# A change to a kernel

A Trainium2 kernel in raw Bass. Each change is traced through the code before it is run; then its result is given, and at the end why.

## The inputs

From the reference program:

~~~python
kernel_name = 'mk_cond_resid_d4_seqx_r4_1e3813'
~~~

The reference program's inputs, by name, type and shape:

~~~text
x: float32 [16, 256, 256]
cond_1024: float32 [16, 256]
L0_cond_Wx: float32 [256, 256]
L0_cond_Wh: float32 [256, 256]
L0_cond_b: float32 [256]
L1_cond_Wx: float32 [256, 1024]
L1_cond_Wh: float32 [256, 1024]
L1_cond_b: float32 [1024]
L2_cond_gate_w: float32 [768, 4]
L2_cond_gate_b: float32 [4]
L2_cond_time_w: float32 [256, 8]
L2_cond_time_b: float32 [8]
L2_cond_ew1: float32 [4, 256, 1024]
L2_cond_eb1: float32 [4, 1024]
L2_cond_ew2: float32 [4, 1024, 256]
L2_cond_eb2: float32 [4, 256]
L2_cond_sw1: float32 [256, 1024]
L2_cond_sb1: float32 [1024]
L2_cond_sw2: float32 [1024, 256]
L2_cond_sb2: float32 [256]
L3_cond_base_up: float32 [256, 256]
L3_cond_base_down: float32 [256, 256]
L3_cond_ln_gamma: float32 [256]
L3_cond_ln_beta: float32 [256]
L3_cond_W1: float32 [256, 256]
L3_cond_bias1: float32 [256]
L3_cond_W2: float32 [256, 8192]
L3_cond_bias2: float32 [8192]
~~~

## The kernel

This version passes the check below. Parts that the changes do not touch are left out, as marked.

~~~python
from contextlib import ExitStack
import concourse.bass as bass
import numpy as np
from concourse import mybir
F32 = mybir.dt.float32
F16 = mybir.dt.float16
I32 = mybir.dt.int32
ALU = mybir.AluOpType
ACT = mybir.ActivationFunctionType
AX_X = mybir.AxisListType.X
P = 128
B, T, D = 16, 256, 256
# ... lines 13 to 19 stand in the diff
SHARED = E
F = 1024
M = F // P
R = 8
K3 = 3 * R
Q = 4
HI, LO = 0, 1
# ... lines 27 to 33 left out
SEGMENTS = [(0, HEAD), (HEAD, WRIST), (WRIST, T)]
IG_TILES = [0, 1, 6, 7]
F_TILES = [2, 3]
O_TILES = [4, 5]
NIG = len(IG_TILES)
TURNS = T // H
F_SLOTS, O_SLOTS = 4, 2
def build_program(nc, a, out, scratch):
    ctx = ExitStack()
    with ctx:
        def sb(name, shape, dt):
            return ctx.enter_context(nc.sbuf_tensor(name, shape, dt))
        def sem(name):
            return ctx.enter_context(nc.semaphore(name))
        X = sb("X", [P, C, B, T], F32)
        XHL = sb("XHL", [P, 2, C, B, T], F16)
        WE = sb("WE", [P, 2 * (E + 1), 2, C * F], F16)
# ... lines 51 to 61 left out
        AW1 = before_sw2[:, 2 * C * D:3 * C * D].rearrange("p (c n) -> p c n", c=C)
# ... lines 63 to 67 left out
        idf = sb("idf", [P, P], F32)
        id64 = sb("id64", [P, P], F16)
        XR = seq[:, 10240:11264].rearrange("p (h c t b) -> p h c t b", h=2, c=C, t=U)
# ... lines 71 to 80 left out
        ig = sb("ig", [P, C * B], F32)
# ... lines 82 to 103 left out
        condT = sb("condT", [P, C, B], F32)
# ... lines 105 to 108 left out
        cond = sb("cond", [B, D], F32)
        sq, ln = gel[0:B, 0, :], gel[0:B, 1, :]
# ... lines 111 to 113 left out
        lnT = sb("lnT", [P, C, B], F32)
# ... lines 115 to 119 left out
        bank = [ctx.enter_context(nc.psum_tensor(f"bank{i}", [P, 512], F32)) for i in range(8)]
# ... lines 121 to 127 stand in the diff
            n = int(np.prod(shape))
# ... lines 129 to 134 left out
        before = late(E, E, B)
# ... lines 136 to 139 left out
        tmp_bm, b1sel = late(2, B, M), late(2, B, M)
# ... lines 141 to 148 stand in the diff
        low = [stage[1][0:K3, 512 * i:512 * (i + 1)].bitcast(F16) for i in range(4)]
        adead = WE[:].rearrange("p j h n -> p (j h n)")
# ... lines 151 to 160 left out
        EARLY = ((0, 0), (0, 1), (1, 0))
        EARLY_PAIR = B // 2 - 2
# ... lines 163 to 171 stand in the diff
            pe_h a_g v_gh v_gl pe_d v_y
# ... lines 173 to 177 left out
        PIECE = 256
        N_RNN, N_LSTM, N_MATRIX = 1, 16, 8
# ... lines 180 to 185 left out
        def lstm_piece(i):
            w, c, gate = i // 8, i // 4 % 2, i % 4
            scale = (S_LSTM, S_LSTM / 2)[w] * (2 if gate == 3 else 1)
            at = slice(gate * D, (gate + 1) * D)
            return (stage[w][:, (i % 8) * PIECE:(i % 8 + 1) * PIECE], scale, LW[:, HI, w, c, at], LW[:, LO, w, c, at])
# ... lines 191 to 194 left out
        def expert_piece(j, i):
            at = slice(i * PIECE, (i + 1) * PIECE)
            part_ = lambda h: WE[:, bass.ds(j, 1), h, at].rearrange("p o n -> p (o n)")
            return stage[0][:, at], S_W1, part_(HI), part_(LO)
        PIECES = 2 * E * N_MATRIX
        def low_block(it):
            return 1 <= it <= 2 * E
        def expert_window(it, u):
# ... lines 203 to 206 left out
                return None
# ... lines 208 to 215 stand in the diff
            return b * 4 + (16 - 4 * r)
        cols = lambda name, k: a[name].rearrange("(m p) -> p m", p=P)
        def small_tables(engine):
# ... lines 219 to 227 left out
            for dst, src in small:
                engine.dma_start(dst, src).then_inc(s["ld_small"], 16)
        def adapter_steps(engine, step):
            first, turns = 3, 2
# ... lines 232 to 239 left out
        def _(sp):
            with nc.allow_non_contiguous_dma(reason="small tables, once"):
                sp.dma_start(cond[:, :], a["cond_1024"]).then_inc(s["ld_cond"], 16)
                wide = lambda w: w.rearrange("(c p) n -> p c n", p=P)
                def load_x(half, quarter):
# ... lines 245 to 252 stand in the diff
                for row in (0, 32):
                    sp.dma_start(bias_rows[row:row + 1, 0:4 * D],
                                 a["L1_cond_b"].rearrange("(a n) -> a n", a=1)).then_inc(s["ld_bias"], 16)
                    sp.dma_start(bias_rows[row:row + 1, 4 * D:5 * D],
                                 a["L0_cond_b"].rearrange("(a n) -> a n", a=1)).then_inc(s["ld_bias"], 16)
# ... lines 258 to 265 stand in the diff
                small_tables(sp)
                sp.wait_ge(s["v_wlo"], N_RNN + N_LSTM // 2)
                sp.dma_start(stage[0][:, :].rearrange("p (c n) -> p c n", c=C), wide(a["L2_cond_sw1"])
                             ).then_inc(s["ld_stage0"], 16)
                sp.wait_ge(s["v_wlo"], LSTM_SPLIT)
                sp.dma_start(stage[1][:, :].rearrange("p (m n) -> p m n", m=M), wide(a["L2_cond_sw2"])
                             ).then_inc(s["ld_stage1"], 16)
                def load_piece(i):
                    j, k = divmod(i, N_MATRIX)
                    sp.wait_ge(s["v_wlo"], SHARED_SPLIT + i + 1 - N_MATRIX if j else LSTM_SPLIT + k + 1)
                    src = a[("L2_cond_ew1", "L2_cond_ew2")[j % 2]][j // 2]
                    at = slice(k * PIECE, (k + 1) * PIECE)
                    if j % 2 == 0:
                        c, cols_ = divmod(k * PIECE, F)
                        src = src[c * P:(c + 1) * P, cols_:cols_ + PIECE]
                    else:
                        src = src[k * P:(k + 1) * P, :]
                    sp.dma_start(stage[0][:, at], src).then_inc(s[f"ld_e{k}"], 16)
                def load_low_part(j, k):
                    if k == 0:
                        if j == 0:
                            sp.wait_ge(s["v_wlo"], SHARED_SPLIT)
# ... lines 288 to 327 left out
            def store_out(b, slot):
                sp.wait_ge(s["a_out"], b * 2 + 2)
                sp.dma_start(out[bass.ds(b, 1), :, :].rearrange("o (k p) d -> p (o k) d", p=P),
                             y4[:, slot]).then_inc(s[f"st_out{slot}"], 16)
            def step(b, r, prev, this, next1, next2):
                if not isinstance(b, int) or b + 4 < B:
                    sp.wait_ge(s["pe_e1"], b + 1)
# ... lines 335 to 340 left out
            for slot in range(2):
                sp.wait_ge(s[f"st_out{slot}"], 16 * (B // 2))
        @block.gpsimd
        def _(pool):
            nc.gpsimd.memset(idf[:], 0.0).then_inc(s["g_const"], 1)
            nc.gpsimd.memset(id64[:], 0.0).then_inc(s["g_const"], 1)
            nc.gpsimd.memset(bias_rows[:], 0.0).then_inc(s["g_const"], 1)
            pool.wait_ge(s["g_const"], 3)
            for ident, one in ((idf, 1.0), (id64, S_AD)):
# ... lines 350 to 371 stand in the diff
                pool.wait_ge(s["p_x1"], H * k + H)
                for c in range(C):
                    x = X[:, c, :, k * H:(k + 1) * H].rearrange("p b t -> p t b")
                    if part_ == HI:
                        nc.gpsimd.tensor_copy(xs[:, HI, c, at, :], x).then_inc(s["p_x1h"], 1)
                    else:
                        pool.wait_ge(s["p_x1h"], C * k + c + 1)
                        nc.gpsimd.tensor_tensor(xs[:, LO, c, at, :], x, xs[:, HI, c, at, :], ALU.subtract
                                                ).then_inc(s["p_x1l"], 1)
            pool.wait_ge(s["a_xr"], 1)
            nc.gpsimd.tensor_tensor(XR[:, LO, 0], X[:, 0, :, 0:U].rearrange("p b t -> p t b"),
# ... lines 383 to 401 stand in the diff
            for e in range(E):
                hot = oh[:, :, e].rearrange("p k (b o) -> p k b o", o=1).to_broadcast([P, 2, B, M])
# ... lines 404 to 424 left out
            pool.wait_ge(s["v_y"], 2 * NB + 2)
# ... lines 426 to 433 left out
            def x3_lo(b, slot):
                pool.wait_ge(s["a_x3"], b + 1)
                x = X[:, :, bass.ds(b, 1), :].rearrange("p c o t -> p c (o t)")
                TT(X3[:, slot, LO], x, X3[:, slot, HI], ALU.subtract).then_inc(s["p_x3"], 1)
# ... lines 438 to 440 left out
        @block.scalar
# ... lines 442 to 447 stand in the diff
                                 (AW1[:, :, :], a["L3_cond_W1"].rearrange("(c p) n -> p c n", p=P))):
                    act.dma_start(dst, src).then_inc(s["ld_first"], 16)
            act.wait_ge(s["v_ln"], 1)
            nc.scalar.activation(st[:, 1:2], st[:, 3:4], ACT.Sqrt).then_inc(s["a_ln"], 1)
# ... lines 452 to 464 stand in the diff
            weight_hi(rnn_piece())
            for m in range(C):
# ... lines 467 to 487 stand in the diff
                nc.scalar.activation(RH[:, r % 2, HI], z, ACT.Tanh, scale=1 / S_RNN).then_inc(s["a_rh"], 1)
# ... lines 489 to 504 left out
            def seed(place_, tiles, done):
                n = tiles.stop - tiles.start
                act.wait_ge(s["p_gate_bias"], 5)
                nc.scalar.activation(place_.rearrange("p (m t) -> p m t", t=H * B),
                                     gate_bias[:, tiles].rearrange("p (m o) -> p m o", o=1).to_broadcast(
                                         [P, n, H * B]), ACT.Copy).then_inc(s[done], 1)
            def seed_f(n):
                turn = n // H
                if n % H == 2 and 2 <= turn < TURNS - 2:
                    act.wait_ge(s["a_tc"], n + 1)
                    slot = (turn + 2) % F_SLOTS
                    seed(FB[:, slot * C * H * B:(slot + 1) * C * H * B], bias_f, "a_f_seed")
# ... lines 517 to 522 left out
            def seed_ig(n):
                turn = n // H
                if n % H == H - 1 and turn < TURNS - 2:
                    act.wait_ge(s["a_tc"], n + 1)
# ... lines 527 to 532 stand in the diff
# ... lines 533 to 544 left out
            def shared_hi(tile, m):
                act.wait_ge(s["pe_d"], tile - 3)
# ... lines 547 to 557 stand in the diff
                    piece += 1
            def block_steps(it, first, last, matrix=False):
                for u in range(U):
                    lstm_gates(it, u)
                    if not first and u > 0:
                        for m in done_tiles(it, u - 1):
# ... lines 564 to 583 stand in the diff
                        if i == 0:
                            act.wait_ge(s["v_const"], 6)
# ... lines 586 to 658 left out
        def _(dve):
# ... lines 660 to 670 left out
            def weight_lo(n, piece):
# ... lines 672 to 681 stand in the diff
            V.memset(c2[:], 0.0).then_inc(s["v_const"], 1)
# ... lines 683 to 688 left out
            V.tensor_scalar(st[:, 3:4], st[:, 2:3], 1.0 / D, 1e-5, ALU.mult, ALU.add).then_inc(s["v_ln"], 1)
# ... lines 690 to 696 stand in the diff
            link(V.tensor_scalar(cond2[:], flat, 2.0, None, ALU.mult))
            link(V.tensor_copy(lasth(RH, HI), flat))
# ... lines 699 to 713 stand in the diff
                link(V.tensor_scalar(bias_hi[:, lo:hi_], bias_rows[:, lo:hi_], scale, None, ALU.mult))
                link(V.tensor_copy(bias_pad[0:1, lo:hi_], bias_hi[0:1, lo:hi_]))
# ... lines 716 to 738 left out
            def x_lo(blk, c):
                dve.wait_ge(s["a_xr"], 2 * blk + c)
                V.tensor_tensor(XR[:, LO, c], X[:, c, :, blk * U:(blk + 1) * U].rearrange("p b t -> p t b"),
                                XR[:, HI, c], ALU.subtract).then_inc(s["v_xl"], 1)
# ... lines 743 to 746 left out
            def split_g(tile, m):
# ... lines 748 to 750 left out
                dve.wait_ge(s["v_gh"], tile + 1 - (NB + 1) * M)
# ... lines 752 to 759 stand in the diff
            def lstm_step(blk, u, rnn=True):
                n = blk * U + u
                slot = u % 2
                hh = LH[:, slot, HI].rearrange("p c b -> p (c b)")
                hl = LH[:, slot, LO].rearrange("p c b -> p (c b)")
                ti, tg = [tig[:, 2 * k:2 * k + 2, :].rearrange("p c b -> p (c b)") for k in range(2)]
                x = X[:, :, :, bass.ds(blk * U + u, 1)].rearrange("p c b o -> p (c b o)")
                dve.wait_ge(s["a_ig"], n + 1)
                if n:
                    dve.wait_ge(s["v_c2"], n)
                V.scalar_tensor_tensor(ig[:], ti, 1.0, tg, ALU.add, ALU.mult)
                dve.wait_ge(s["a_f"], n + 1)
                V.scalar_tensor_tensor(fc[:], tf[:], 1.0, c2[:], ALU.add, ALU.mult).then_inc(s["v_fc"], 1)
                dve.wait_ge(s["pe_o"], n + 1)
                o_slot = n // H % O_SLOTS * 2 * C * H * B
                V.reduce_sum(oz[:], OB[:, o_slot:o_slot + 2 * C * H * B].rearrange(
                    "p (a m t b) -> p m t b a", a=2, m=C, t=H)[:, :, u % H], AX_X).then_inc(s["v_oz"], 1)
# ... lines 777 to 783 stand in the diff
                    dve.wait_ge(s["v_x2"], n)
                V.scalar_tensor_tensor(h2[:], to[:], 1.0, tc[:], ALU.add, ALU.mult).then_inc(s["v_h2"], 1)
# ... lines 786 to 798 stand in the diff
            weight_lo(0, rnn_piece())
# ... lines 800 to 813 stand in the diff
            def cut_sums(h, ks):
                if h == HI:
                    dve.wait_ge(s["v_x2p"], 2 * (U // H) * (NB - 1))
                for k in ks:
                    lo, hi_ = spans[k]
                    free(V.reduce_sum(part[:, h, k, :], xhl[:, h, :, lo:hi_], AX_X))
            def seg_sums():
                dve.wait_ge(s["v_sum"], 2 * (NB - 1))
# ... lines 822 to 837 left out
            def silu_cond():
# ... lines 839 to 841 left out
            def last_weights():
# ... lines 843 to 846 left out
            def modulation():
# ... lines 848 to 853 left out
# ... lines 854 to 860 stand in the diff
                V.tensor_tensor(low_f[:], low_bank, low_bias[:], ALU.add).then_inc(s["v_low"], 1)
            def low_lo(g, k):
                dve.wait_ge(s["a_low"], g + 1)
                r = slice(k * R // 2, (k + 1) * R // 2)
                part_ = lambda h: rows[:, h, bass.ds(g, 1)].rearrange("p o r d -> p (o r) d")[:, r]
                V.scalar_tensor_tensor(part_(LO), low_f[:].rearrange("p (d r) -> p r d", r=R)[:, r], S_LOW, part_(HI),
# ... lines 867 to 878 stand in the diff
# ... lines 879 to 1066 left out
        def _(pe):
            MM = nc.tensor.matmul
# ... lines 1069 to 1073 left out
            pe.sem_inc(s["pe_d"], M)
# ... lines 1075 to 1122 stand in the diff
                    z = RB[:, m * G * B:(m + 1) * G * B]
                    MM(z, bias_pad[:, 4 * D + m * P:4 * D + (m + 1) * P], ones_pad[:, 0:G * B],
                       start=(m == 0), stop=False, skip_group_check=True)
                    for c in range(C):
# ... lines 1127 to 1134 stand in the diff
                    rnn_x(blk, r // G)
                if n > 0:
                    pe.wait_ge(s["a_rh"], n)
                for m in range(C):
# ... lines 1139 to 1150 stand in the diff
                                      start=False, stop=(c == C - 1), skip_group_check=True)
                    last.then_inc(s["pe_r"], 1)
                    return
                for m in range(C):
                    for c in range(C):
                        last = MM(z[:, :, m, r % G], RW[:, HI, 1, c, m * P:(m + 1) * P], RH[:, old, :, c],
                                  start=False, stop=(c == C - 1), skip_group_check=True)
                last.then_inc(s["pe_r"], 1)
            def lstm_step(blk, u):
# ... lines 1160 to 1178 left out
                for i, tile in enumerate(IG_TILES):
                    for c in range(C):
                        last = MM(z_ig[:, i], w(HI, c, tile), LH[:, old, LO, c], start=False, stop=(c == C - 1),
                                  skip_group_check=True)
                last.then_inc(s["pe_ig"], 1)
                if u % H == 3 and 2 <= turn < TURNS - 2:
                    pe.wait_ge(s["a_f_seed"], turn - 1)
                for i, tile in enumerate(F_TILES):
                    for c in range(C):
                        MM(z_f[:, i], w(HI, c, tile), LH[:, old, HI, c], start=False, stop=False, skip_group_check=True)
                        MM(z_f[:, i], w(LO, c, tile), LH[:, old, HI, c], start=False, stop=False, skip_group_check=True)
# ... lines 1190 to 1218 left out
            def shared_hidden(blk, m, halves=range(C)):
                tile = blk * M + (M + m)
# ... lines 1221 to 1226 stand in the diff
                hidden(tile, lambda h, c: SW1[:, h, c, m * P:(m + 1) * P],
                       lambda h, c: XHL[:, h, c, :, bass.ds(blk * U, U)], HB[m % 2], free, halves)
            def shared_down(blk, m, halves=range(C)):
                if m == 0 and 0 in halves:
                    pe.wait_ge(s["v_y"], 2 * blk + 2)
                    if blk == 0:
                        pe.wait_ge(s["v_wlo"], SHARED_SPLIT)
# ... lines 1234 to 1253 left out
            def ig_x(turn, i):
                pe.wait_ge(s["p_x1l"], C * (turn + 1))
                if turn >= 2:
                    pe.wait_ge(s["a_ig_seed"], turn - 1)
                lstm_x(IG[turn % 2][:, i * H * B:(i + 1) * H * B], IG_TILES[i], turn, turn < 2, i == 0)
            def f_x(turn, i, n):
                pe.wait_ge(s["p_x1l"], C * (turn + 1))
                if turn >= F_SLOTS:
                    pe.wait_ge(s["a_f_seed"], turn - 3)
                if turn:
                    pe.wait_ge(s["a_f"], n + 1)
                at = (turn % F_SLOTS * C + i) * H * B
                lstm_x(FB[:, at:at + H * B], F_TILES[i], turn, turn < F_SLOTS, turn == i == 0)
# ... lines 1267 to 1284 left out
            pe.wait_ge(s["v_wlo"], N_RNN)
            pe.wait_ge(s["v_const"], 5)
# ... lines 1287 to 1308 stand in the diff
                for k in range(2):
# ... lines 1310 to 1320 left out
            def last_logits():
                pe.wait_ge(s["v_sum"], 2 * NB)
# ... lines 1323 to 1326 left out
            def spread_logits():
                pe.wait_ge(s["v_gate"], 2)
                MM(RB[:, P:P + E * B], ones_e[:, :], lg_diag[:].rearrange("p e b -> p (e b)"), start=True, stop=True,
                   skip_group_check=True).then_inc(s["pe_gate"], 1)
# ... lines 1331 to 1341 stand in the diff
                            if kind == "h":
                                shared_hidden(it - 1, m, halves)
# ... lines 1344 to 1349 stand in the diff
                            low_rank(it - 1, LOW_WINDOWS.index(u), (it - 1) * M + (M + done))
# ... lines 1351 to 1366 left out
            pe.wait_ge(s["a_g"], (NB + 1) * M)
# ... lines 1368 to 1422 left out
            def step(b, r, prev, this, next1, next2):
# ... lines 1424 to 1441 left out
                if prev:
# ... lines 1443 to 1452 left out
                    for tt in range(2):
                        for l in range(C):
                            last = three(bank[2 + tt][:, 0:256], lambda h: MH[:, 1 - slot, h, l, tt * P:(tt + 1) * P],
# ... lines 1456 to 1463 stand in the diff
    stream = [(kind, m, c) for kind, m in jobs for c in range(C)]
# ... lines 1465 to 1476 left out
def done_tiles(it, u):
# ... lines 1478 to 1495 stand in the diff
# ... lines 1496 to 1498 left out
GELU_SET = "gelu_and_others"
def kernel(**inputs):
# ... lines 1501 to 1510 left out
    scratch = nc.dram_tensor("scratch", (3, B * R, Q, D), F16, kind="Internal").ap()
# ... lines 1512 to 1514 left out
~~~

## The check

Each version is built for the chip and then run in the instruction-level simulator with its race detector on. The run must end, and the outputs must be finite and agree with the reference within bounds. A version can fail by a data race, a semaphore race, a deadlock, NaN or inf, wrong values, a read of memory that it has not written, or a refusal by the build. The simulator fills memory that was never written with NaN and refuses most reads of bytes that still belong to an earlier tile.

## Change 1, to the kernel above

~~~diff
--- before.py
+++ after.py
@@ -13,7 +13,7 @@
 C = D // P
 U = 16
 NB = T // U
-PAIR_FROM = 1
+LAG = 8
 G = 8
 H = 4
 E = 4
@@ -121,7 +121,7 @@
         IG, FB, OB = bank[0:2], bank[2], bank[3]
         RB, HB, YB = bank[4], bank[5:7], bank[7]
         low_bank = HB[0][:, 256:256 + LOW_N]
-        x_bank = [bank[0:4], [*bank[5:8], bank[1]]]
+        x_bank, cond_bank = bank[5:7], bank[7]
         mid_bank = [bank[0:2], bank[6:8]]
         place = [0]
         def late(*shape):
@@ -141,8 +141,9 @@
         tmp_y = late(C, 3 * B)
         ybias = late(C, 3, B)
         idx_f = late(2, B)
-        xhl_flat = XHL[:].rearrange("p h c b t -> p (h c b t)")
-        xin = xhl_flat.bitcast(F32).rearrange("p (s b d) -> p s b d", s=2, b=B)
+        x_home = WE[:, E:2 * E].rearrange("p j h n -> p (j h n)")
+        xin = x_home.bitcast(F32).rearrange("p (s b d) -> p s b d", s=2, b=B)
+        xin_first = WE[:, 0, 0, 0:4 * D].bitcast(F32).rearrange("p (s d) -> p s d", s=2)
         w2_in = stage[1].rearrange("p (c n) -> p c n", c=C)
         dead = stage[0]
         down, up, upT = [dead[:, i * C * D:(i + 1) * C * D].rearrange("p (c n) -> p c n", c=C) for i in range(3)]
@@ -163,9 +164,9 @@
         mid = fdead[:, 2048:3072].rearrange("p (s c t) -> p s c t", s=2, c=C)
         y4 = fdead[:, 3072:4096].rearrange("p (s k d) -> p s k d", s=2, k=2)
         names = """ld_stage0 ld_stage1 ld_e0 ld_e1 ld_e2 ld_e3 ld_e4 ld_e5 ld_e6 ld_e7 ld_small ld_first ld_cond ld_bias ld_rnn
-            ld_x0 ld_x1 ld_x2 ld_x3 ld_x4 ld_x5 ld_x6 ld_x7
+            ld_xf ld_x0 ld_x1 ld_x2 ld_x3 ld_x4 ld_x5 ld_x6 ld_x7
             ld_updown ld_low0 ld_low1 ld_low2 ld_low3 st_scratch st_out0 st_out1
-            a_whi v_wlo g_const v_const pe_x a_x v_x
+            a_whi v_wlo g_const v_const pe_xf a_xf v_xf pe_x a_x v_x
             pe_cond v_cond a_cond v_gate pe_gate a_gate v_xr v_x2p v_sum
             a_xr p_xr v_xl pe_rx pe_r v_rz a_rh  p_rlo p_x1 p_x1h p_x1l
             ld_gate_bias p_gate_bias a_ig_seed a_f_seed a_o_seed pe_ig pe_f pe_o v_oz a_ig a_f v_fc v_c2 a_tc v_hh v_h2 v_hl v_x2
@@ -208,8 +209,17 @@
             before_ = min(it - 1, 2 * E) * len(EXPERT_LOW) + max(it - 1 - 2 * E, 0) * len(EXPERT)
             i = before_ + windows.index(u)
             return i if i < PIECES else None
-        def x_tiles(half, i):
-            return X[:, i % C, 4 * (i // C):4 * (i // C) + 4, half * P:(half + 1) * P]
+        def x_tile(k):
+            half, i = divmod(k, 8)
+            lo = 0 if half else U
+            return (X[:, i % C, 4 * (i // C):4 * (i // C) + 4, half * P + lo:(half + 1) * P],
+                    x_bank[k % 2][:, :].rearrange("p (b t) -> p b t", b=4)[:, :, lo:])
+        def first_tile(c):
+            return X[:, c, :, 0:U], x_bank[c][:, 0:B * U].rearrange("p (b t) -> p b t", b=B)
+        def load_first(engine, batches):
+            for b in batches:
+                engine.dma_start(xin_first[U * (b % G):U * (b % G) + U, b // G, :], a["x"][b, 0:U, :]
+                                 ).then_inc(s["ld_xf"], 16)
         def in_slot(b, slot):
             return b * 8 + (16 - 8 * slot)
         def in_quarter(b, r):
@@ -245,8 +255,7 @@
                     some = slice(4 * quarter, 4 * quarter + 4)
                     sp.dma_start(xin[:, half, some, :], a["x"][some, half * P:(half + 1) * P, :].rearrange("b t d -> t b d")
                                  ).then_inc(s[f"ld_x{half * 4 + quarter}"], 16)
-                for quarter in range(4):
-                    load_x(0, quarter)
+                load_first(sp, range(G))
                 for w, name in enumerate(("L0_cond_Wx", "L0_cond_Wh")):
                     sp.dma_start(rnn_raw[:, w], wide(a[name])).then_inc(s["ld_rnn"], 16)
                 sp.wait_ge(s["g_const"], 3)
@@ -258,8 +267,9 @@
                 for w, name in enumerate(("L1_cond_Wx", "L1_cond_Wh")):
                     sp.dma_start(stage[w][:, :].rearrange("p (c n) -> p c n", c=C), wide(a[name])
                                  ).then_inc(s[f"ld_stage{w}"], 16)
-                for quarter in range(4):
-                    load_x(1, quarter)
+                for half in range(2):
+                    for quarter in range(4):
+                        load_x(half, quarter)
                 for i, tile in [*enumerate(IG_TILES), *enumerate(O_TILES, NIG), *enumerate(F_TILES, NIG + 2 * C)]:
                     sp.dma_start(gate_bias[:, i:i + 1], a["L1_cond_b"][tile * P:(tile + 1) * P].rearrange("(p o) -> p o", o=1)
                                  ).then_inc(s["ld_gate_bias"], 16)
@@ -350,22 +360,20 @@
                 nc.gpsimd.affine_select(out=ident[:], in_=ident[:], compare_op=ALU.not_equal, fill=one,
                                         base=0, pattern=[[-1, P]], channel_multiplier=1
                                         ).then_inc(s["g_const"], 1)
-            def rnn_step(blk, r):
-                n = blk * U + r
-                slot = r % 2
-                x = X[:, :, :, blk * U + r]
+            def rnn_step(n):
+                slot = n % 2
+                x = X[:, :, :, n]
+                if n in (U, P):
+                    pool.wait_ge(s["a_x"], 4 * (1 + n // P))
+                    pool.wait_ge(s["v_x"], 4 * (1 + n // P))
                 pool.wait_ge(s["a_rh"], n + 1)
                 nc.gpsimd.tensor_tensor(RH[:, slot, LO], rf[:, slot], RH[:, slot, HI], ALU.subtract
                                         ).then_inc(s["p_rlo"], 1)
                 nc.gpsimd.tensor_tensor(x, x, rf[:, slot], ALU.add).then_inc(s["p_x1"], 1)
-                if n >= H and n % H < 2:
-                    split_x1(n // H - 1, n % H)
-                if blk == 0 and r in X_LO_FIRST:
-                    x_lo(1, X_LO_FIRST.index(r))
-            def x_lo(blk, c):
-                pool.wait_ge(s["a_xr"], 2 * blk + c)
-                nc.gpsimd.tensor_tensor(XR[:, LO, c], X[:, c, :, blk * U:(blk + 1) * U].rearrange("p b t -> p t b"),
-                                        XR[:, HI, c], ALU.subtract).then_inc(s["p_xr"], 1)
+                if n % H == H - 1:
+                    split_x1(n // H, HI)
+                if n >= H and n % H == 0:
+                    split_x1(n // H - 1, LO)
             def split_x1(k, part_):
                 xs = XS[:, k * H // G % 2]
                 at = slice(k * H % G, k * H % G + H)
@@ -383,19 +391,17 @@
                                     XR[:, HI, 0], ALU.subtract).then_inc(s["p_xr"], 1)
             pool.wait_ge(s["v_xr"], 2)
             pool.wait_ge(s["p_xr"], 1)
-            for r in range(U):
-                rnn_step(0, r)
+            for n in range(LAG):
+                rnn_step(n)
             pool.wait_ge(s["ld_gate_bias"], 16 * 8)
             g, o = slice(C, NIG), slice(NIG, NIG + C)
             for part_, scale in ((slice(0, C), S_LSTM), (g, 2 * S_LSTM), (o, S_LSTM), (bias_f, S_LSTM)):
                 nc.gpsimd.tensor_scalar(gate_bias[:, part_], gate_bias[:, part_], scale, None, ALU.mult
                                         ).then_inc(s["p_gate_bias"], 1)
             nc.gpsimd.memset(gate_bias[:, NIG + C:NIG + 2 * C], 0.0).then_inc(s["p_gate_bias"], 1)
-            for it in range(NB - 1):
-                for r in range(U):
-                    rnn_step(it + 1, r)
-            for part_ in (HI, LO):
-                split_x1(T // H - 1, part_)
+            for n in range(LAG, T):
+                rnn_step(n)
+            split_x1(T // H - 1, LO)
             pool.wait_ge(s["v_oh"], 1)
             TT = nc.gpsimd.tensor_tensor
             steps = 0
@@ -442,6 +448,7 @@
         def _(act):
             act.sem_inc(s["a_g"], M)
             with nc.allow_non_contiguous_dma(reason="small tables, once"):
+                load_first(act, range(G, B))
                 for dst, src in ((gamma[:, :], a["L3_cond_ln_gamma"].partition_broadcast(B)),
                                  (beta[:, :], a["L3_cond_ln_beta"].partition_broadcast(B)),
                                  (bias1[:, :], cols("L3_cond_bias1", C)),
@@ -452,13 +459,15 @@
             def weight_hi(piece):
                 view, scale, hi, _lo = piece
                 nc.scalar.activation(hi, view, ACT.Copy, scale=scale).then_inc(s["a_whi"], 1)
-            def x_first_half(i):
-                act.wait_ge(s["pe_x"], i + 1)
-                nc.scalar.activation(x_tiles(0, i), bank[i % 4][:, :].rearrange("p (b t) -> p b t", b=4), ACT.Copy
-                                     ).then_inc(s["a_x"], 1)
-            for i in (0, 2, 4, 6):
-                x_first_half(i)
-            act.wait_ge(s["a_x"], 4)
+            def x_out(k):
+                act.wait_ge(s["pe_x"], k + 1)
+                dst, src = x_tile(k)
+                nc.scalar.activation(dst, src, ACT.Copy).then_inc(s["a_x"], 1)
+            nc.scalar.preload_act_table_set(GELU_SET)
+            act.wait_ge(s["pe_xf"], 1)
+            dst, src = first_tile(0)
+            nc.scalar.activation(dst, src, ACT.Copy).then_inc(s["a_xf"], 1)
+            act.wait_ge(s["a_xf"], 1)
             nc.scalar.activation(XR[:, HI, 0], X[:, 0, :, 0:U].rearrange("p b t -> p t b"), ACT.Copy
                                  ).then_inc(s["a_xr"], 1)
             act.wait_ge(s["ld_rnn"], 32)
@@ -467,21 +476,21 @@
                 if m == 0:
                     act.wait_ge(s["pe_cond"], 3)
                     act.wait_ge(s["ld_first"], 16 * N_FIRST)
-                hid = bank[4][:, 64 + m * B:64 + (m + 1) * B].rearrange("p (o b) -> p o b", o=1).to_broadcast([P, 2, B])
+                hid = cond_bank[:, 64 + m * B:64 + (m + 1) * B].rearrange("p (o b) -> p o b", o=1).to_broadcast([P, 2, B])
                 nc.scalar.activation(hidT[:, m], hid, ACT.Gelu,
                                      bias=bias1[:, m:m + 1]).then_inc(s["a_cond"], 1)
             nc.scalar.preload_act_table_set(GELU_TANH_SET)
             act.wait_ge(s["v_cond"], 1)
             nc.scalar.activation(tcond[:, :], condT[:, :, :].rearrange("p c b -> p (c b)"), ACT.Tanh, scale=0.5
                                  ).then_inc(s["a_cond"], 1)
-            def rnn_step(blk, r):
-                n = blk * U + r
-                if blk < PAIR_FROM:
+            def rnn_step(n):
+                r = n % U
+                if n < LAG:
                     z = RB[:, 0:C * G * B].rearrange("p (m t b) -> p m t b", m=C, t=G)[:, :, r % G]
                     act.wait_ge(s["pe_r"], n + 1)
                 else:
                     z = rz[:]
-                    act.wait_ge(s["v_rz"], n + 1 - PAIR_FROM * U)
+                    act.wait_ge(s["v_rz"], n + 1 - LAG)
                 if not isinstance(n, int) or n >= 2:
                     act.wait_ge(s["p_x1"], n - 1)
                 nc.scalar.activation(rf[:, r % 2], z, ACT.Tanh, scale=1 / S_RNN)
@@ -527,6 +536,8 @@
                     seed(IG[turn % 2][:, 0:NIG * H * B], bias_ig, "a_ig_seed")
             def x_hi(blk, c):
                 act.wait_ge(s["pe_rx"], 2 * blk)
+                act.wait_ge(s["a_x"], 4 if blk < NB // 2 else 8)
+                act.wait_ge(s["v_x"], 4 if blk < NB // 2 else 8)
                 nc.scalar.activation(XR[:, HI, c], X[:, c, :, blk * U:(blk + 1) * U].rearrange("p b t -> p t b"),
                                      ACT.Copy).then_inc(s["a_xr"], 1)
             def gelu(tile, m, scale, bias, banks):
@@ -547,11 +558,9 @@
                 nc.scalar.activation(GH[:, m % 4, HI], HB[m % 2][:, 0:256], ACT.Gelu_apprx_tanh,
                                      scale=1 / S_W1, bias=sb1[:, m:m + 1]).then_inc(s["a_g"], 1)
             piece = 0
-            for r in range(U):
-                rnn_step(0, r)
-                if r in X_HI_FIRST:
-                    x_hi(1, X_HI_FIRST.index(r))
-                for _ in range(LSTM_PIECES[r]):
+            for n in range(LAG):
+                rnn_step(n)
+                for _ in range(LSTM_PIECES[n]):
                     if piece % 8 == 0:
                         act.wait_ge(s[f"ld_stage{piece // 8}"], 16)
                     weight_hi(lstm_piece(piece))
@@ -564,20 +573,24 @@
                             shared_hi(it * M + m, m)
                     i = expert_window(it, u)
                     if i is not None:
+                        if i == E * N_MATRIX:
+                            act.wait_ge(s["pe_x"], 16)
                         act.wait_ge(s[f"ld_e{i % N_MATRIX}"], 16 * (i // N_MATRIX + 1))
                         weight_hi(expert_piece(i // N_MATRIX, i % N_MATRIX))
                     lstm_cell(it, u)
                     seed_f(it * U + u)
                     seed_o(it * U + u)
-                    if not last:
-                        rnn_step(it + 1, u)
+                    if it * U + u + LAG < T:
+                        rnn_step(it * U + u + LAG)
                     if not first:
                         for m in done_tiles(it, u):
                             shared_full(it * M + m, m)
                     seed_ig(it * U + u)
-                    x_at = X_HI_LOW if low_block(it) else X_HI
-                    if it < NB - 2 and u in x_at:
-                        x_hi(it + 2, x_at.index(u))
+                    if it < NB - 1 and u in X_HI:
+                        x_hi(it + 1, X_HI.index(u))
+                    for k in X_OUT[u] if first else ():
+                        if k % 2 == 0:
+                            x_out(k)
                     for i in SHARED_PIECES[u] if first else ():
                         if i % N_MATRIX == 0:
                             act.wait_ge(s[f"ld_stage{i // N_MATRIX}"], 32)
@@ -672,10 +685,10 @@
                 view, scale, hi, lo = piece
                 dve.wait_ge(s["a_whi"], n + 1)
                 V.scalar_tensor_tensor(lo, view, scale, hi, ALU.mult, ALU.subtract).then_inc(s["v_wlo"], 1)
-            def x_out(half, i):
-                dve.wait_ge(s["pe_x"], half * 8 + i + 1)
-                V.tensor_copy(x_tiles(half, i), x_bank[half][i % 4][:, :].rearrange("p (b t) -> p b t", b=4)
-                              ).then_inc(s["v_x"], 1)
+            def x_out(k):
+                dve.wait_ge(s["pe_x"], k + 1)
+                dst, src = x_tile(k)
+                V.tensor_copy(dst, src).then_inc(s["v_x"], 1)
             V.memset(bias_pad[:], 0.0).then_inc(s["v_const"], 1)
             V.memset(ones_pad[:], 1.0).then_inc(s["v_const"], 1)
             V.memset(ones_e[:, :], 1.0).then_inc(s["v_const"], 1)
@@ -690,7 +703,7 @@
             dve.wait_ge(s["a_ln"], 1)
             link(V.reciprocal(st[:, 0:1], st[:, 1:2]))
             dve.wait_ge(s["pe_cond"], 1)
-            V.tensor_copy(condT[:].rearrange("p c b -> p (c b)"), bank[4][:, 0:C * B]).then_inc(s["v_cond"], 1)
+            V.tensor_copy(condT[:].rearrange("p c b -> p (c b)"), cond_bank[:, 0:C * B]).then_inc(s["v_cond"], 1)
             dve.wait_ge(s["v_cond"], 1)
             flat = condT[:].rearrange("p c b -> p (c b)")
             lasth = lambda H, part: H[:, 1, part].rearrange("p c b -> p (c b)")
@@ -699,15 +712,14 @@
             link(V.tensor_tensor(lasth(RH, LO), flat, lasth(RH, HI), ALU.subtract))
             link(V.tensor_copy(lasth(LH, HI), cond2[:]))
             V.tensor_tensor(lasth(LH, LO), cond2[:], lasth(LH, HI), ALU.subtract).then_inc(s["v_cond"], 1)
-            x_out(0, 1)
-            x_out(0, 3)
+            dve.wait_ge(s["pe_xf"], 1)
+            dst, src = first_tile(1)
+            V.tensor_copy(dst, src).then_inc(s["v_xf"], 1)
+            dve.wait_ge(s["v_xf"], 1)
+            V.tensor_copy(XR[:, HI, 1], X[:, 1, :, 0:U].rearrange("p b t -> p t b")).then_inc(s["v_xr"], 1)
             dve.wait_ge(s["ld_first"], 16 * N_FIRST)
             link(V.scalar_tensor_tensor(ln[:, :], ln[:, :], st[:, 0:1], gamma[:, :], ALU.mult, ALU.mult))
             V.tensor_tensor(ln[:, :], ln[:, :], beta[:, :], ALU.add).then_inc(s["v_ln"], 1)
-            for i in (5, 7):
-                x_out(0, i)
-            dve.wait_ge(s["pe_cond"], 2)
-            V.tensor_copy(lnT[:].rearrange("p c b -> p (c b)"), bank[4][:, C * B:2 * C * B]).then_inc(s["v_cond"], 1)
             dve.wait_ge(s["ld_bias"], 64)
             dve.wait_ge(s["v_const"], 4)
             def bias_parts(lo, hi_, scale):
@@ -752,8 +764,6 @@
                 V.tensor_tensor(GH[:, m % 4, LO], gel[:, m % 2], GH[:, m % 4, HI], ALU.subtract
                                 ).then_inc(s["v_gl"], 1)
             def rnn_sum(n):
-                if n < PAIR_FROM * U:
-                    return
                 pair = RB[:, :].rearrange("p (a m t b) -> p m t b a", a=2, m=C, t=G)[:, :, n % G]
                 dve.wait_ge(s["pe_r"], n + 1)
                 V.reduce_sum(rz[:], pair, AX_X).then_inc(s["v_rz"], 1)
@@ -777,7 +787,7 @@
                 dve.wait_ge(s["v_fc"], n + 1)
                 V.scalar_tensor_tensor(c2[:], fc[:], 0.5, ig[:], ALU.mult, ALU.add).then_inc(s["v_c2"], 1)
                 if rnn and u % G:
-                    rnn_sum(n + U)
+                    rnn_sum(n + LAG)
                 dve.wait_ge(s["a_tc"], n + 1)
                 V.scalar_tensor_tensor(hh, to[:], 1.0, tc[:], ALU.add, ALU.mult).then_inc(s["v_hh"], 1)
                 if not isinstance(n, int) or n > 0:
@@ -786,13 +796,14 @@
                 dve.wait_ge(s["v_h2"], n + 1)
                 V.tensor_tensor(hl, h2[:], hh, ALU.subtract).then_inc(s["v_hl"], 1)
                 if rnn and u % G == 0:
-                    rnn_sum(n + U)
+                    rnn_sum(n + LAG)
                 dve.wait_ge(s["p_x1"], n + 1)
                 V.scalar_tensor_tensor(x, h2[:], 0.5, x, ALU.mult, ALU.add).then_inc(s["v_x2"], 1)
-            dve.wait_ge(s["v_x"], 4)
-            V.tensor_copy(XR[:, HI, 1], X[:, 1, :, 0:U].rearrange("p b t -> p t b")).then_inc(s["v_xr"], 1)
             bias_parts(4 * D, 5 * D, S_RNN)
             dve.sem_inc(s["v_const"], 1)
+            dve.wait_ge(s["pe_cond"], 2)
+            V.tensor_copy(lnT[:].rearrange("p c b -> p (c b)"), cond_bank[:, C * B:2 * C * B]
+                          ).then_inc(s["v_cond"], 1)
             dve.wait_ge(s["v_xr"], 1)
             V.tensor_tensor(XR[:, LO, 1], X[:, 1, :, 0:U].rearrange("p b t -> p t b"),
                             XR[:, HI, 1], ALU.subtract).then_inc(s["v_xr"], 1)
@@ -800,14 +811,8 @@
             bias_parts(0, 3 * D, S_LSTM)
             bias_parts(3 * D, 4 * D, 2 * S_LSTM)
             dve.sem_inc(s["v_const"], 1)
-            piece = 0
-            for r in range(U):
-                rnn_sum(r)
-                for _ in range(LSTM_PIECES[r]):
-                    weight_lo(N_RNN + piece, lstm_piece(piece))
-                    piece += 1
-                if r in X_STEPS:
-                    x_out(1, r - X_STEPS[0])
+            for piece in range(N_LSTM):
+                weight_lo(N_RNN + piece, lstm_piece(piece))
             cut = [HEAD // U, WRIST // U]
             spans = [(cut[0] * U, HEAD), (HEAD, cut[0] * U + U), (cut[1] * U, WRIST), (WRIST, cut[1] * U + U)]
             counts = [T, T - (WRIST - HEAD), T - HEAD]
@@ -854,7 +859,7 @@
             z_e = RB[0:E, 0:3 * B]
             extras = {2: seg_sums, 3: lambda: cut_sums(HI, (0, 1)), 4: lambda: cut_sums(HI, (2, 3)),
                       5: lambda: cut_sums(LO, (0, 1)), 6: lambda: cut_sums(LO, (2, 3)), 7: seg_sums2, 8: means,
-                      9: modulation, 10: means2, 13: last_weights, 1: silu_cond}
+                      10: modulation, 11: means2, 13: last_weights, 1: silu_cond}
             def add_bias(g):
                 dve.wait_ge(s["pe_w2"], g + 1)
                 dve.wait_ge(s["ld_bias2"], g * 64 + 64)
@@ -867,12 +872,14 @@
                                        ALU.mult, ALU.subtract).then_inc(s["v_lowlo"], 1)
             def block_steps(it, first, last, matrix=False):
                 for u in range(U):
-                    lstm_step(it, u, not last)
+                    lstm_step(it, u, it * U + u + LAG < T)
                     if last and u in extras:
                         extras[u]()
-                    x_at = X_LO_LOW if low_block(it) else X_LO
-                    if it < NB - 2 and u in x_at:
-                        x_lo(it + 2, x_at.index(u))
+                    if it < NB - 1 and u in X_LO:
+                        x_lo(it + 1, X_LO.index(u))
+                    for k in X_OUT[u] if first else ():
+                        if k % 2:
+                            x_out(k)
                     if u in QUARTERS:
                         split_x2(it, QUARTERS.index(u))
                     if not first:
@@ -1075,48 +1082,48 @@
             pe.wait_ge(s["g_const"], 5)
             pe.wait_ge(s["ld_cond"], 16)
             for c in range(C):
-                last = nc.tensor.transpose(bank[4][:, c * B:(c + 1) * B], cond[:, c * P:(c + 1) * P], idf[0:B, 0:B])
+                last = nc.tensor.transpose(cond_bank[:, c * B:(c + 1) * B], cond[:, c * P:(c + 1) * P], idf[0:B, 0:B])
             last.then_inc(s["pe_cond"], 1)
-            def transpose_x(half, i):
+            def transpose_x(k):
+                half, i = divmod(k, 8)
                 if i % C == 0:
                     pe.wait_ge(s[f"ld_x{half * 4 + i // C}"], 16)
-                if half == 0 and i >= 4:
-                    pe.wait_ge(s["v_x" if i % 2 else "a_x"], (i - 4) // 2 + 1)
-                elif half == 1 and i < 4:
-                    pe.wait_ge(s["v_x"], 4)
-                    pe.wait_ge(s["a_x"], 4)
-                elif half == 1:
-                    pe.wait_ge(s["v_x"], 4 + i - 3)
-                for k in range(4):
-                    last = nc.tensor.transpose(x_bank[half][i % 4][:, k * P:(k + 1) * P],
-                                               xin[:, half, 4 * (i // C) + k, (i % C) * P:(i % C + 1) * P], idf[:])
+                if k < 2:
+                    pe.wait_ge(s["v_xf" if k % 2 else "a_xf"], 1)
+                else:
+                    pe.wait_ge(s["v_x" if k % 2 else "a_x"], k // 2)
+                for j in range(4):
+                    last = nc.tensor.transpose(x_bank[k % 2][:, j * P:(j + 1) * P],
+                                               xin[:, half, 4 * (i // C) + j, (i % C) * P:(i % C + 1) * P], idf[:])
                 last.then_inc(s["pe_x"], 1)
-            for i in range(8):
-                transpose_x(0, i)
+            pe.wait_ge(s["ld_xf"], 16 * B)
+            for c in range(C):
+                for half in range(2):
+                    last = nc.tensor.transpose(x_bank[c][:, half * P:(half + 1) * P],
+                                               xin_first[:, half, c * P:(c + 1) * P], idf[:])
+            last.then_inc(s["pe_xf"], 1)
             pe.wait_ge(s["v_ln"], 2)
             pe.wait_ge(s["v_cond"], 1)
             for c in range(C):
-                last = nc.tensor.transpose(bank[4][:, (C + c) * B:(C + c + 1) * B], ln[:, c * P:(c + 1) * P],
+                last = nc.tensor.transpose(cond_bank[:, (C + c) * B:(C + c + 1) * B], ln[:, c * P:(c + 1) * P],
                                            idf[0:B, 0:B])
             last.then_inc(s["pe_cond"], 1)
             pe.wait_ge(s["v_cond"], 3)
             pe.wait_ge(s["ld_first"], 16 * N_FIRST)
             for m in range(C):
                 for c in range(C):
-                    last = MM(bank[4][:, 64 + m * B:64 + (m + 1) * B], AW1[:, c, m * P:(m + 1) * P], lnT[:, c, :],
+                    last = MM(cond_bank[:, 64 + m * B:64 + (m + 1) * B], AW1[:, c, m * P:(m + 1) * P], lnT[:, c, :],
                               start=(m == 0 and c == 0), stop=(c == C - 1), skip_group_check=True)
             last.then_inc(s["pe_cond"], 1)
             def rnn_x(blk, g):
-                if blk > 1:
-                    pe.wait_ge(s["v_xl"], (blk - 1) * 2)
-                elif blk:
-                    pe.wait_ge(s["p_xr"], 3)
+                if blk:
+                    pe.wait_ge(s["v_xl"], blk * 2)
                 else:
                     pe.wait_ge(s["v_xr"], 2)
                     pe.wait_ge(s["p_xr"], 1)
                 done = blk * U + g * G
-                if done > PAIR_FROM * U:
-                    pe.wait_ge(s["v_rz"], done - PAIR_FROM * U)
+                if done > LAG:
+                    pe.wait_ge(s["v_rz"], done - LAG)
                 elif done:
                     pe.wait_ge(s["a_rh"], done)
                 for m in range(C):
@@ -1127,8 +1134,8 @@
                         last = three(z, lambda h: RW[:, h, 0, c, m * P:(m + 1) * P],
                                      lambda h: XR[:, h, c, g * G:(g + 1) * G].rearrange("p t b -> p (t b)"), False)
                 last.then_inc(s["pe_rx"], 1)
-            def rnn_step(blk, r):
-                n = blk * U + r
+            def rnn_step(n):
+                blk, r = divmod(n, U)
                 old = (r + 1) % 2
                 z = RB[:, :].rearrange("p (a m t b) -> p a m t b", a=2, m=C, t=G)
                 if r % G == 0 and n > 0:
@@ -1139,12 +1146,12 @@
                     for c in range(C):
                         MM(z[:, 0, m, r % G], RW[:, LO, 1, c, m * P:(m + 1) * P], RH[:, old, HI, c],
                            start=False, stop=False, skip_group_check=True)
-                        if blk < PAIR_FROM:
+                        if n < LAG:
                             MM(z[:, 0, m, r % G], RW[:, HI, 1, c, m * P:(m + 1) * P], RH[:, old, HI, c],
                                start=False, stop=False, skip_group_check=True)
                 if n > 0:
                     pe.wait_ge(s["p_rlo"], n)
-                if blk < PAIR_FROM:
+                if n < LAG:
                     for m in range(C):
                         for c in range(C):
                             last = MM(z[:, 0, m, r % G], RW[:, HI, 1, c, m * P:(m + 1) * P], RH[:, old, LO, c],
@@ -1221,6 +1228,8 @@
                 def free():
                     if blk == 0 and m == 0:
                         pe.wait_ge(s["v_wlo"], LSTM_SPLIT + N_MATRIX)
+                        pe.wait_ge(s["a_x"], 8)
+                        pe.wait_ge(s["v_x"], 8)
                     if m == 0:
                         pe.wait_ge(s["v_x2p"], 2 * (U // H) * (blk + 1))
                     pe.wait_ge(s["a_g"], tile - 1)
@@ -1287,22 +1296,24 @@
             pe.wait_ge(s["v_cond"], 3)
             pe.wait_ge(s["a_cond"], 2)
             rnn_x(0, 0)
-            for r in range(U):
-                rnn_step(0, r)
-                if r in X_STEPS:
-                    transpose_x(1, r - X_STEPS[0])
-                if r >= FIG_STEP:
-                    if r == FIG_STEP:
-                        pe.wait_ge(s["v_wlo"], N_RNN + N_LSTM // 2)
-                        pe.wait_ge(s["v_const"], 6)
-                    if r - FIG_STEP < NIG:
-                        ig_x(0, r - FIG_STEP)
-                    else:
-                        f_x(0, r - FIG_STEP - NIG, 0)
+            for n in range(LAG):
+                rnn_step(n)
+                if n == LAG - 3:
+                    pe.wait_ge(s["v_wlo"], N_RNN + N_LSTM // 2)
+                    pe.wait_ge(s["v_const"], 6)
+                    ig_x(0, 0)
+                    ig_x(0, 1)
+                elif n == LAG - 2:
+                    ig_x(0, 2)
+                    ig_x(0, 3)
+                elif n == LAG - 1:
+                    f_x(0, 0, 0)
+                    f_x(0, 1, 0)
             for i in range(C):
                 o_x(0, i, 0)
+            for k in X_OUT[0]:
+                transpose_x(k)
             pe.wait_ge(s["v_wlo"], LSTM_SPLIT)
-            pe.wait_ge(s["v_x"], 12)
             def modulation():
                 pe.wait_ge(s["v_seg"], 1)
                 pe.wait_ge(s["a_rh"], T)
@@ -1331,11 +1342,11 @@
             def block_steps(it, first, last, matrix=False):
                 for u in range(U):
                     lstm_step(it, u)
-                    if not last:
-                        rnn_step(it + 1, u)
-                    elif u == 7:
+                    if it * U + u + LAG < T:
+                        rnn_step(it * U + u + LAG)
+                    elif u == 9:
                         modulation()
-                    elif u == 12:
+                    elif u == 13:
                         logits()
                     if not first:
                         for kind, m, halves in fills(it)[u]:
@@ -1344,6 +1355,9 @@
                             else:
                                 shared_down(it - 1, m, halves)
                     next_x(it * U + u)
+                    if first and u + 1 < U:
+                        for k in X_OUT[u + 1]:
+                            transpose_x(k)
                     if matrix:
                         if u in LOW_WINDOWS:
                             done = [m for kind, m, _ in sum(fills(it)[:u], []) if kind == "h" and m % 2 == 0][-1]
@@ -1456,8 +1470,8 @@
                                          lambda h: weff[1 - slot, 1][:, h, l, :], False, l == C - 1)
                         last.then_inc(s["pe_out"], 1)
             adapter_steps(pe, step)
-HALVES = [0, 2, 3, 2, 2, 3, 2, 2, 0, 2, 3, 2, 2, 3, 2, 2]
-HALVES_LOW = [0, 2, 3, 2, 3, 3, 2, 3, 0, 2, 3, 2, 1, 1, 2, 3]
+HALVES = [0, 3, 2, 1, 3, 2, 2, 3, 0, 3, 2, 1, 3, 2, 2, 3]
+HALVES_LOW = [0, 3, 2, 1, 3, 2, 2, 3, 1, 3, 3, 1, 2, 1, 2, 3]
 def fill_table(halves_):
     jobs = [("h", 0), ("h", 1)] + [job for m in range(2, M) for job in (("h", m), ("d", m - 2))]
     jobs += [("d", M - 2), ("d", M - 1)]
@@ -1478,18 +1492,15 @@
     return [m for kind, m, halves in fills(it)[u] if kind == "h" and C - 1 in halves]
 N_SCRATCH = 16 * Q * C * 3 * 4
 N_FIRST, N_SMALL = 4, 14
-LSTM_PIECES = [0, 0, 2, 2] + [1] * 12
-X_STEPS = list(range(4, 12))
-X_HI_FIRST, X_LO_FIRST = (11, 12), (13, 14)
-X_HI, X_LO = (10, 14), (11, 15)
-X_HI_LOW, X_LO_LOW = (9, 13), (10, 15)
-FIG_STEP = 10
+LSTM_PIECES = [2] * LAG
+X_HI, X_LO = (4, 6), (5, 7)
+X_OUT = [(2 * u, 2 * u + 1) if u < 4 else (u,) if u >= 8 else () for u in range(U)]
 QUARTERS = (4, 9, 14)
-X_TILES = [[("f", 0)], [("f", 1), ("o", 0), ("o", 1)], [("ig", 0)], [("ig", 1), ("ig", 2), ("ig", 3)],
-           [("f", 0), ("f", 1)], [("o", 0)], [("o", 1), ("ig", 0), ("ig", 1)], [("ig", 2), ("ig", 3)]]
-EXPERT, EXPERT_LOW = (1, 5, 8, 13), (1, 6, 9, 12, 14)
+X_TILES = [[], [], [("f", 0), ("f", 1), ("o", 0)], [("ig", 0), ("ig", 1), ("ig", 2), ("ig", 3), ("o", 1)],
+           [], [("f", 0), ("f", 1), ("o", 0)], [("o", 1), ("ig", 0), ("ig", 1)], [("ig", 2), ("ig", 3)]]
+EXPERT, EXPERT_LOW = (1, 11, 13, 15), (1, 9, 12, 14, 15)
 SUMS, SUMS_LAST, ADD_Y = (0, 3), (0, 1), (1, 2)
-SHARED_PIECES = [(u,) for u in range(U - 2)] + [(U - 2, U - 1), ()]
+SHARED_PIECES = [(), (), (), (0,), (1,), (2, 3), (4,), (5,), (6,), (7,), (8, 9), (10,), (11, 12), (13,), (14,), (15,)]
 LOW_N = 256
 LOW_D = LOW_N // R
 LOW_WINDOWS = (12, 13)
~~~

### Trace

1. Hunks in order.
 - Constants: `PAIR_FROM` goes, `LAG = 8` comes.
 - Banks: `x_bank` is banks 5-6, `cond_bank` is bank 7.
 - `xin` moves from XHL to `WE[:, E:2 * E]`; `xin_first` is in `WE[:, 0, 0, 0:4 * D]`.
 - New semaphores are ld_xf, pe_xf, a_xf and v_xf.
 - Helpers `x_tile`, `first_tile` and `load_first` appear; SP and ACT load orders change.
 - Pool: `rnn_step(n)`, `split_x1` timing, a wait at n = 16 and 128.
 - ACT: first tile, `rnn_step`, `x_hi` waits, `x_out`, a pe_x wait before expert piece 32.
 - DVE: x copies, position of lnT, `rnn_sum(n + LAG)`, extras.
 - PE: transposes, `rnn_x` waits, prologue, modulation and logits steps.
 - Tables: HALVES, X_TILES, EXPERT, SHARED_PIECES, X_OUT and others.

2. Shapes of the input homes. WE has 10 slots of 2*2048 fp16. Slots 4 to 7 hold 16384 fp16, or 8192 fp32, and `xin` needs 2*16*256 = 8192. `xin_first` has 1024 fp16 = 512 fp32 = 2*256. `load_first` puts batch b at rows 16*(b%8), plane b//8. The transpose puts plane `half` at columns half*128, so column 16b+t, which is what `first_tile` reads. ld_xf reaches 16*16 = 256 = `16 * B`, and only the total is waited for.

3. Is WE overwritten before it is read? `expert_piece` 0 writes `WE[0]` in block 1, and ACT waited `pe_xf` 1 long before. Piece 32 is the first with j = 4, and `act.wait_ge(s["pe_x"], 16)` precedes it. The DVE low half follows a_whi. The definitions of `rnn_raw` and `before_sw2` are left out, so their overlap with slots 4-7 cannot be read; nothing printed places them there.

4. Banks 5 and 6. `transpose_x(0)` and `(1)` wait a_xf and v_xf. For k = 2 the wait is a_x >= 1, and x_out(0) was the last reader of bank 5. For k = 15, v_x >= 7 means tiles 1,3,...,13 were copied. X_OUT gives 0-7 at u = 0..3 and 8-15 at u = 8..15, 16 in all. PE emits tiles for u+1 after step u, ACT and DVE copy them at u+1: no cycle. Shared hidden tile 0 waits a_x 8 and v_x 8 in `free`, before it takes banks 5 and 6. The position of the `free()` call in `hidden` is left out.

5. Bank 7. DVE reads `cond_bank` before v_cond 1, PE then writes the ln transposes. lnT is the third v_cond, after the LO copy. PE waits 3 before the matmuls, and `a_cond` 2 before the RNN, so YB is free in block 1. Does the later lnT form a cycle? It waits pe_cond 2, which needs v_ln 2, and that increment stands earlier in the DVE stream. No cycle.

6. RB and the pair form. For n < 8 all products go to half 0 and ACT reads RB. At n = 8, r % G == 0, so `rnn_x(0, 1)` runs with `start=(m == 0)`. The Trainium skill's PSUM page says that clears the bits of the whole bank on those quadrants, so the unwritten half 1 is overwritten first and then added to. The wait is a_rh 8. At n = 16 it is v_rz 8, and `rnn_sum(15)` is the eighth. At n = 248 it is v_rz 240, matching.

7. RNN against LSTM in time. PE emits `rnn_step(n + 8)` after `lstm_step(n)`; ACT emits it after `lstm_cell(n)`. DVE's `rnn_sum(n + LAG)` stands before v_hh of n, and waits for pe_r n+9, which needs a_rh n+8 and p_rlo n+8 from one step earlier. The last is n = 247, giving 255; all four engines use the same bound.

8. XR refill. `x_hi(1, 0)` at u = 4 waits pe_rx 2, reached by `rnn_x(0,1)` emitted at u = 0. a_xr is 1 before, then 2 and 3; `x_lo(1, c)` waits 2 and 3. v_xl becomes 2 at u = 7; `rnn_x(1, 0)` at PE u = 8 waits `blk * 2` = 2. Does Pool add into column 16 before XR is read? Its a_rh 17 needs those matmuls, so the reads are over. Block 8 is refilled in block 7 behind a_x 8 and v_x 8.

9. X itself. x_out of half 0 writes columns 16 to 127 only, so Pool's steps 0-15 are disjoint. Pool waits 4 of each at n = 16 and 8 of each at n = 128. The first four of each semaphore are exactly tiles 0-7.

10. `split_x1`. HI of k at n = 4k+3 waits p_x1 4k+4, reached. LO follows at n = 4k+4. Turn t+1 tiles are taken from step 4t+1 at the earliest, and need LO(t+1), at RNN step 4t+8, which PE emitted at step 4t. An X_TILES entry at 4t would still come after it, but those are empty. Turn 63 needs n = 255 and the final LO, emitted by LSTM step 247. Both four-step halves of X_TILES list 2 f, 2 o and 4 ig. `next_x` is left out; the prologue fills turn 0 only, which fits turn+1. Overwriting XS of turn k-4 is ordered through pe_r of a step issued after its use; matmuls complete in program order by the TensorE page.

11. Prologue. PE at n = 5 waits v_wlo 9 (pieces 0-7, ACT after steps 0-3), and p_x1l 2 (Pool at n = 4). v_const 6 comes from DVE before its LSTM pieces. All reachable. The gate-bias scaling on Pool needs only SP loads that wait for nothing later.

12. Fill tables. HALVES sums to 16+16 = 32; HALVES_LOW to 16+16 = 32, equal to 16 jobs in halves. For HALVES, h7 ends at u = 13, and d7 is at u = 15, after shared_hi at u = 14. d6 starts at u = 14 and h6 ended at 11. hi(4), in ACT's u = 8, needs d0, finished at u = 4. h2 starts at u = 2 and needs gelu of h0, at ACT u = 2. For HALVES_LOW, h7 takes both halves at u = 12 and h6 ends at u = 10. Does `low_rank` at u = 12 or 13 clear an open group in HB[0]? No even hidden tile is open there: unit 26 at u = 13 is d5.

13. Pieces and extras. SHARED_PIECES lists 0..15 once. EXPERT counts stay 5 and 4, total 8*5+6*4 = 64. PE modulation at u = 9 waits a_rh 256, emitted at ACT u = 7; DVE's modulation at u = 10 follows. means2 at 11 precedes PE logits at 13, and last_weights stands after DVE's step 13. Most of the waits inside these are left out, as is SP's low-part schedule.

14. Weighing. No printed wait fails and no unordered pair was found. The riskiest access is the transposes' use of HB banks beside the LSTM, closed by the a_x 8 and v_x 8 waits in `free`. The residual risk sits in left-out lines. The forecast is that the version passes.

Verdict before the run: it passes the check (chance of passing: 80 in 100).

### Result

The version failed with a data race.

~~~text
PsumBankConflict: PSUM bank conflict (core 0): Activation WRITE(bank2) and the earlier PE WRITE(bank2) both use PSUM bank 2, partitions 0-31, and nothing orders them: the earlier instruction is PE instruction #942 and engine Activation is only synchronized with PE instructions through #920.
Prior Instruction I-16278 :  PE Matmult out=[dt.float32@bank2_set+448:[[512, 128], [1, 64]]] in=[dt.float16@seq_set+12224:[[12288, 128], [1, 64]], dt.float16@seq_set+1408:[[12288, 128], [1, 128]]] start_tensor_calc=False stop_tensor_calc=False tile_size=(128, 128) tile_position=(0, 0) 
Current Instruction I-2143 : ACT Activation wait:S[p_gate_bias]>=5 out=[dt.float32@bank2_set:[[512, 128], [1, 128]]] in=[dt.float32@gate_bias_set+8:[[10, 128], [1, 2], [0, 64]], 0, 1, 0] func=ActivationFunctionType.Copy  update:S[a_f_seed]++1
~~~

## Trying a fix

The message pairs an ACT seed of bank 2, columns 0-127, with PE instruction #942 writing 64 columns from 448; ACT is ordered only through PE #920. `FB` slots are 128 columns wide: 448 = 3 * 128 + 64 is slot 3, tile 1, so `f_x(3, 1, 10)`, and the seed is `seed_f(10)`, for turn 4, slot 0. The changed `X_TILES` puts both f tiles at index 2. PE issues them after `lstm_step(10)`, while the seed waits only for `a_tc` 11, which needs nothing after that step. Different slots still share the bank. The f tiles must precede `lstm_step` of a step with n % H == 2. Index 1 does this, as index 5 already does. The o tile at index 3 likely runs a similar risk with `seed_o`, so the first half copies the second.

~~~diff
--- before.py
+++ after.py
@@ -1497,5 +1497,5 @@
 X_OUT = [(2 * u, 2 * u + 1) if u < 4 else (u,) if u >= 8 else () for u in range(U)]
 QUARTERS = (4, 9, 14)
-X_TILES = [[], [], [("f", 0), ("f", 1), ("o", 0)], [("ig", 0), ("ig", 1), ("ig", 2), ("ig", 3), ("o", 1)],
+X_TILES = [[], [("f", 0), ("f", 1), ("o", 0)], [("o", 1), ("ig", 0), ("ig", 1)], [("ig", 2), ("ig", 3)],
            [], [("f", 0), ("f", 1), ("o", 0)], [("o", 1), ("ig", 0), ("ig", 1)], [("ig", 2), ("ig", 3)]]
 EXPERT, EXPERT_LOW = (1, 11, 13, 15), (1, 9, 12, 14, 15)
~~~

The f matmuls now precede the step whose `a_tc` the seed awaits, so the seed is ordered behind them. Each half still lists 2 f, 2 o and 4 ig tiles. `LO` of turn t+1 comes at RNN step 4t+8, issued by PE at step 4t, so index 1 adds no cycle, even at n = 1. The o tiles return to residues 1 and 2, which the kernel before used. The remaining risk is a second fault hidden by this one. Chance of passing: 80 in 100.

The patched version passed the check.

The pass confirms that the f tiles at index 1 cure the ordering; the patched version was not run on a chip. It gives up the even half's later places. "waits only for `a_tc` 11" is inexact: `seed` also waits `p_gate_bias` 5. "must precede" is too strong: index 3 would do, behind PE's `a_f_seed` wait. The move of the o tile rests on a guess at left-out lines and was not tested alone.

## Why change 1 failed

The rule is that two engines on one PSUM bank and quadrant must be ordered, even at disjoint columns; the Trainium skill's PSUM page agrees with the check. Before the change the f tiles stood at indices 0, 1 and 4 of `X_TILES`. Each was issued before the LSTM step whose results the next seed awaits, through `a_tc`.

A chip can be harmed when the accesses overlap (not run): the page reports `PSUM_COLLISION`, status 1004, and mostly dropped ScalarE writes. It measured TensorE against ScalarE writes at disjoint columns on one host only.

The trace in hindsight. Step 10 stopped early. It counts the tiles in each half of `X_TILES` and tests the readiness and reuse of XS, but does not ask who else uses bank 2 in the step to which the tiles move. No step visited `seed_f`.

The printed lines to compare were `if n % H == 2 and 2 <= turn < TURNS - 2` and `[("f", 0), ("f", 1), ("o", 0)]` at index 2. The wait `pe.wait_ge(s["a_f"], n + 1)` in `f_x` orders the tiles after the gate's read, not after or before the seed. The second half, with its f tiles at index 5, was sound, and the patched version uses that pattern twice.

Step 14's "no unordered pair was found" therefore reflects a pair that was not looked for. Step 7 also misstates an order: `rnn_sum(n + LAG)` stands before v_hh only where `u % G` is nonzero; at u = 0 and 8 it follows v_hl. That slip is not part of this failure.

To carry over. When a schedule table moves matmuls to another step, list every other engine's access to the same PSUM bank and quadrant, seeds and neighbouring steps included, and name the wait or chain of waits that orders each pair, even at disjoint columns.
